# A change to a kernel

A Trainium2 kernel in raw Bass. Each change is traced through the code before it is run; then its result is given, and at the end why.

## The inputs

The reference program's inputs, by name, type and shape:

~~~text
L0_attn_a_x: float32 [4, 512, 128]
L0_attn_a_W: float32 [400, 128]
L0_attn_b_Wi: float32 [128, 128]
L0_attn_b_Wf: float32 [128, 128]
L0_attn_b_Wg: float32 [128, 128]
L0_attn_b_conv_i: float32 [128, 4]
L0_attn_b_conv_f: float32 [128, 4]
L0_attn_b_g_norm_weight: float32 [128]
L0_attn_b_Wo: float32 [128, 128]
L0_ffn_gate_w: float32 [8, 128]
L0_ffn_expert_bias: float32 [8]
L0_ffn_w1: float32 [8, 128, 352]
L0_ffn_w2: float32 [8, 352, 128]
L0_ffn_w3: float32 [8, 128, 352]
~~~

## The kernel

This version passes the check below. Parts that the changes do not touch are left out, as marked.

~~~python
from contextlib import ExitStack
import concourse.bass as bass
from concourse import mybir
F32 = mybir.dt.float32
BF16 = mybir.dt.bfloat16
I32 = mybir.dt.int32
U32 = mybir.dt.uint32
ALU = mybir.AluOpType
ACT = mybir.ActivationFunctionType
AX = mybir.AxisListType
ADD, SUB, MUL = ALU.add, ALU.subtract, ALU.mult
P = 128
B, T, C = 4, 512, 128
NT = B * T // P
TB = T // P
H, HS = 16, 8
VW = HS + 1
GH = 4
NG = H // GH
GROUPS = B * NG
NE, HID = 8, 352
HC = [(0, 128), (128, 128), (256, 96)]
HP = P * len(HC)
TOPK = 2
HT = NT // 2
JOBS = 24
LN_EPS = 1e-5
LOG_EPS = 1e-7
CONV_K = 4
NEG = -1e30
OFF = [(i, j) for i in range(1, TB) for j in range(i)]
# ... lines 32 to 37 stand in the diff
        plan += [("diag", r), ("far", r), ("diag", r + 1), ("far", r + 1), ("mid", r)]
    return plan
PLAN = unit_plan()
def block_at(r, i, j):
    if i == j:
        return PLAN.index(("diag", r)), P * j
    if j == 1:
        return PLAN.index(("mid", r - r % 2)), 256 * (r % 2) + P * (i - 2)
    u = PLAN.index(("far", r))
    return (u, P * (i - 1)) if j == 0 else (u, 384)
def build(nc, x, W, Wi, Wf, Wg, conv_i, conv_f, gnw, Wo, gate_w, ebias, w1, w2, w3, out):
    x_rows = x.rearrange("b (t p) c -> p (b t) c", p=P)
    out_rows = out.rearrange("b (t p) c -> p (b t) c", p=P)
    xr = [nc.dram_tensor(f"routed_rows{hf}", [JOBS * P, C], F32, kind="Internal").ap() for hf in range(2)]
    parts_d = nc.dram_tensor("parts", [2, 2, H, 5, HS, T], BF16, kind="Internal").ap()
    gates_d = nc.dram_tensor("gates", [2, 2, H, 3, T], BF16, kind="Internal").ap()
    yr = [nc.dram_tensor(f"routed_out{hf}", [JOBS * P, C], F32, kind="Internal").ap() for hf in range(2)]
    with ExitStack() as ctx:
        def sb(name, shape, dt=F32):
            return ctx.enter_context(nc.sbuf_tensor(name, shape, dt))
        def sem(name):
            return ctx.enter_context(nc.semaphore(name))
        ps = ctx.enter_context(nc.psum_tensor("ps", [P, 8, 512], F32))
        ident = sb("ident", [P, P])
# ... lines 62 to 74 left out
        WT = sb("WT", [P, 3 * C + H])
# ... lines 76 to 99 left out
        s_xT = sem("s_xT")
# ... lines 101 to 103 left out
        def link(ins, who="dve"):
            count[who] += 1
            engine, done = own[who]
            ins.then_inc(done, 1)
            engine.wait_ge(done, count[who])
        def bc(ap, shape):
            return ap.to_broadcast(shape)
        def norm_tiles(hf, piece):
            return range(HT * hf, HT * hf + HT) if piece is None else range(HT * hf + 2 * piece, HT * hf + 2 * piece + 2)
        def norm_stats(n, hf, piece=None):
            v = nc.vector
            t = norm_tiles(hf, piece)
            for i in t:
                ins = v.bn_stats(st6[:, i, :], xt[:, i, :])
            link(ins)
            for i in t:
                ins = v.bn_aggr(mv[:, i, :], st6[:, i, :])
            if piece in (None, HT // 2 - 1):
                ins.then_inc(s_var, 1)
            elif piece == HT // 4 - 1:
                ins.then_inc(s_first_var, 1)
# ... lines 125 to 134 left out
        def norm_apply(n, hf, piece=None):
# ... lines 136 to 142 left out
            for i in norm_tiles(hf, piece):
                v.tensor_scalar(xh[:, i, :], xt[:, i, :], mv[:, i, 0:1], lnr[:, i:i + 1], SUB, MUL).then_inc(s_norm, 1)
        def turn_tensor(n, c, bank):
            pe = nc.tensor
            pe.wait_ge(s_norm, NT * n + 4 * c + 4)
            for k in range(4):
                i = 4 * c + k
                ins = pe.transpose(ps[:, bank, P * k:P * k + P], xh[:, i, :], ident[:, :])
            ins.then_inc(s_xTp, 1)
        def turn_scalar(n, c, bank):
            a = nc.scalar
            a.wait_ge(s_xTp, 4 * n + c + 1)
            a.activation(xT[:, 512 * c:512 * c + 512], ps[:, bank, :], ACT.Copy).then_inc(s_xT, 1)
# ... lines 156 to 168 left out
        first = sb("first", [P, NE])
# ... lines 170 to 172 left out
        slots = sb("slots", [P, 2, TOPK, HT], U32)
        jobf = sb("jobf", [P, JOBS])
        job_expert = sb("job_expert", [P, 2, JOBS], I32)
        room = sb("room", [P, (2 * B + B) * T])
        qk = room[:, 0:2 * B * T].rearrange("p (n b t) -> p n b t", n=2, b=B)
        GT = room[0:H, 2 * B * T:3 * B * T].rearrange("p (b t) -> p b t", b=B)
# ... lines 179 to 183 left out
        def asb(name, shape, dt=F32):
            return att.enter_context(nc.sbuf_tensor(name, shape, dt))
        Wrows = asb("Wrows", [P, 3, C])
        Wgr = asb("Wgr", [H, C])
        gwr = asb("gwr", [NE, C])
        PP = asb("PP", [P, 2, UNITS, 512])
        rest = asb("rest", [P, 2, T])
        mx = asb("mx", [P, B, 2])
        mxa = asb("mxa", [P, B, 2])
        fs = asb("fs", [P, B])
        feps = asb("feps", [P, B])
        va = asb("va", [P, NT, H, VW])
        z = asb("z", [P, NT, H])
        az = asb("az", [P, NT, H])
        lg = asb("lg", [P, NT, H])
        Gt = asb("Gt", [P, B, TB, H])
        Ct = asb("Ct", [P, B, TB, H])
        dec = asb("dec", [P, B, NOFF, H])
# ... lines 202 to 211 stand in the diff
        YS = asb("YS", [P, TB, H, VW])
        rn = asb("rn", [P, TB, H])
        s_wT = sem("s_wT")
        s_wTc = sem("s_wTc")
        s_qkp = sem("s_qkp")
        s_qk = sem("s_qk")
# ... lines 218 to 232 left out
        s_vp = sem("s_vp")
# ... lines 234 to 237 left out
        s_S = sem("s_S")
        s_A = sem("s_A")
        s_Q = sem("s_Q")
        s_D = sem("s_D")
        s_E = sem("s_E")
        s_PD = sem("s_PD")
        s_pv = sem("s_pv")
        s_Oo = sem("s_Oo")
        s_Od = sem("s_Od")
# ... lines 247 to 253 stand in the diff
        STORES = 16 * 10
        def proj_sync():
            sp = nc.sync
            for b in range(B):
                sp.dma_start(xt[:, TB * b:TB * b + TB, :], x_rows[:, TB * b:TB * b + TB, :]).then_inc(s_x, 16)
            sp.dma_start(Wrows[:, :, :], W[0:3 * C, :].rearrange("(n p) c -> p n c", p=P)).then_inc(s_w, 16)
            sp.dma_start(Wgr[:, :], W[3 * C:3 * C + H, :]).then_inc(s_w, 16)
            sp.dma_start(gwr[:, :], gate_w).then_inc(s_w, 16)
            sp.dma_start(ebt[:, :], ebias.partition_broadcast(P)).then_inc(s_eb, 16)
        def fill_sync():
            sp = nc.sync
            sp.wait_ge(s_const, 4)
            for t in (QS, KS):
                rows96 = t[72:96].rearrange("p s h t -> p (s h t)").bitcast(F32).rearrange("p (n c) -> p n c", c=C)
                sp.dma_start(rows96, bc(zeros[0:24, :].unsqueeze(1), [24, rows96.shape[1], C])).then_inc(s_fill, 16)
                gates = t[96:102].rearrange("p s h (n c) -> p (s h n) c", c=P)
                sp.dma_start(gates, bc(onesb[0:6, :].unsqueeze(1), [6, gates.shape[1], P])).then_inc(s_fill, 16)
        def clear_sync():
            sp = nc.sync
            sp.wait_ge(s_const, NCONST)
            for hf in range(2):
                sp.dma_start(xr[hf].rearrange("(p n) c -> p n c", p=P),
                             bc(zeros[:, :].unsqueeze(1), [P, JOBS, C])).then_inc(s_zero, 16)
        def stack_sync(n):
            sp, b, half, slot = nc.sync, n // 2, n % 2, n % 2
            if half == 0:
# ... lines 280 to 283 left out
                for which, pieces in ((0, 3), (1, 5)):
                    for k in range(pieces):
                        sp.dma_start(parts_d[b % 2, which, :, k, :, :], part[:, b % 2, which, k % 3, :]).then_inc(s_store, 16)
                sp.wait_ge(s_gpart, GPARTS * (b + 1))
                for n2 in range(2):
# ... lines 289 to 295 stand in the diff
                             parts_d[b % 2, 0, heads, 0:3, :, :].rearrange("h k d t -> (k d) h t")).then_inc(s_stack[slot], 16)
                sp.dma_start(KS[24 * k:24 * k + 24, slot, :, :],
                             parts_d[b % 2, 1, heads, k:k + 3, :, :].rearrange("h k d t -> (k d) h t")).then_inc(s_stack[slot], 16)
            if n >= 2:
                sp.wait_ge(s_D, 8 * (n - 1))
            sp.dma_start(QS[96:99, slot, :, :], gates_d[b % 2, 0, heads].rearrange("h k t -> k h t")).then_inc(s_stack[slot], 16)
            sp.dma_start(KS[99:102, slot, :, :], gates_d[b % 2, 1, heads].rearrange("h k t -> k h t")).then_inc(s_stack[slot], 16)
        def const_pool():
# ... lines 304 to 309 left out
            part1(ident, 0.0)
            triangle(ident, ALU.not_equal, 1.0, 0, [[-1, P]], 1)
# ... lines 312 to 316 left out
            g.memset(va[:, :, :, HS:VW], 1.0).then_inc(s_const, 1)
# ... lines 318 to 324 left out
            bound_pool(0)
            part1(trib, 1.0)
            triangle(trib, ALU.is_ge, 0.0, -1, [[1, P]], -1)
            g.iota(iom8[:, :], [[1, NE]], base=-8, channel_multiplier=0, allow_small_or_imprecise_dtypes=True).then_inc(s_const, 1)
            g.iota(iojob[:, :], [[1, JOBS]], base=0, channel_multiplier=0, allow_small_or_imprecise_dtypes=True).then_inc(s_const, 1)
# ... lines 330 to 336 stand in the diff
            g = nc.gpsimd
            g.wait_ge(s_mx, 4 * (hf + 1))
            b2 = slice(2 * hf, 2 * hf + 2)
            g.partition_all_reduce(mxa[:, b2, :].rearrange("p b n -> p (b n)"), mx[:, b2, :].rearrange("p b n -> p (b n)"),
                                   P, bass.bass_isa.ReduceOp.max).then_inc(s_mxa, 1)
        def weights_tensor():
# ... lines 343 to 345 left out
            for n in range(3):
                pe.transpose(ps[:, 7, P * n:P * n + P], Wrows[:, n, :], ident[:, :])
            pe.transpose(ps[:, 7, 3 * P:3 * P + H], Wgr[:, :], ident[0:H, 0:H])
            pe.transpose(ps[:, 7, 3 * P + H:3 * P + H + NE], gwr[:, :], ident[0:NE, 0:NE]).then_inc(s_wT, 1)
        def proj_tensor(b):
            pe = nc.tensor
            if b >= 2:
                pe.wait_ge(s_xT, b - 1)
            turn_tensor(0, b, b % 2)
            pe.wait_ge(s_xT, b + 1)
            if b == 0:
                pe.wait_ge(s_wTc, 2)
            for n in range(2):
                if b:
                    pe.wait_ge(s_qk, 2 * b - 1 + n)
                pe.matmul(ps[:, 2 + n, :], WT[:, C * n:C * n + C], xT[:, T * b:T * b + T],
# ... lines 362 to 364 left out
            for t in range(TB):
                i = TB * b + t
                ins = pe.matmul(ps[:, 4 + t // 2, 256 * (t % 2):256 * (t % 2) + C + H], xT[:, P * i:P * i + P],
                                WT[:, 2 * C:3 * C + H], start=True, stop=True)
            ins.then_inc(s_vzp, 1)
        def gates_tensor(hf):
# ... lines 371 to 375 left out
            for o, m in ((0, tri), (HT * H, ones)):
                ins = pe.matmul(ps[:, 6, o:o + HT * H], m[:, :], lg[:, HT * hf:HT * hf + HT, :].rearrange("p t h -> p (t h)"),
                                start=True, stop=True)
            ins.then_inc(s_gp, 1)
            pe.wait_ge(s_gt, hf + 1)
            for b in range(2 * hf, 2 * hf + 2):
# ... lines 382 to 385 left out
                for i in range(TB):
                    ins = pe.transpose(ps[0:H, 7, P * i:P * i + P], Gt[:, b, i, :], ident[:, :])
                ins.then_inc(s_gTp, 1)
        def proj_scalar(b):
            a = nc.scalar
            if b == 0:
                a.wait_ge(s_wT, 1)
                a.activation(WT[:, :], ps[:, 7, 0:3 * C + H], ACT.Copy).then_inc(s_wTc, 1)
                a.activation(gwT[:, :], ps[:, 7, 3 * C + H:3 * C + H + NE], ACT.Copy).then_inc(s_wTc, 1)
            turn_scalar(0, b, b % 2)
            for n in range(2):
                a.wait_ge(s_qkp, 2 * b + n + 1)
                a.activation(qk[:, n, b, :], ps[:, 2 + n, :], ACT.Copy).then_inc(s_qk, 1)
            a.wait_ge(s_vzp, b + 1)
            a.wait_ge(s_const, 6)
            for t in range(0, TB, 2):
                i = TB * b + t
                src = ps[:, 4 + t // 2, :].rearrange("p (n c) -> p n c", n=2)
                for k in range(2):
                    a.activation(va[:, i + k, :, 0:HS], src[:, k, 0:C].rearrange("p (h d) -> p h d", h=H), ACT.Copy)
                a.activation(z[:, i:i + 2, :], src[:, :, C:C + H], ACT.Copy).then_inc(s_vz, 1)
        def gates_scalar(hf):
# ... lines 408 to 411 left out
            link(a.activation(az[:, t], az[:, t], ACT.Exp, scale=-1.0), who="act")
            a.activation(az[:, t], az[:, t], ACT.Ln, bias=1.0).then_inc(s_l, 1)
        def decays_scalar(hf):
# ... lines 415 to 417 left out
            a.activation(dec[:, b2], dec[:, b2], ACT.Exp).then_inc(s_exp, 1)
            a.activation(rowf[:, b2, 1:TB, :], rowf[:, b2, 1:TB, :], ACT.Exp).then_inc(s_exp, 1)
        def gates_vector(hf):
# ... lines 421 to 426 left out
            own, whole = (ps[:, 6, o:o + HT * H].rearrange("p (b t h) -> p b t h", b=2, t=TB) for o in (0, HT * H))
# ... lines 428 to 434 left out
            for i in range(1, TB):
                v.tensor_tensor(dec[:, b2, n:n + i, :], bc(Ct[:, b2, i:i + 1, :], [P, 2, i, H]), Gt[:, b2, 0:i, :], SUB)
                n += i
            v.tensor_tensor(rowf[:, b2, 1:TB, :], Gt[:, b2, 1:TB, :], Ct[:, b2, 1:TB, :], SUB).then_inc(s_dif, 1)
        def gate_rows_vector(b):
            v = nc.vector
            v.wait_ge(s_gTp, b + 1)
            v.tensor_copy(GT[:, b, :], ps[0:H, 7, :]).then_inc(s_gT, 1)
# ... lines 443 to 448 left out
        def bound_scale_vector(hf):
# ... lines 450 to 452 left out
            link(v.tensor_scalar(mxa[:, b2, :], mxa[:, b2, :], 1e-8, None, MUL))
            link(v.tensor_tensor(fs[:, b2], mxa[:, b2, 0], mxa[:, b2, 1], MUL))
            link(v.tensor_scalar(fs[:, b2], fs[:, b2], 1e-20, 1e30, ALU.max, ALU.min))
            link(v.reciprocal(fs[:, b2], fs[:, b2]))
            link(v.tensor_scalar(fs[:, b2], fs[:, b2], 1.25, 1.0, MUL, ALU.min))
            v.tensor_scalar(feps[:, b2], fs[:, b2], LOG_EPS, None, MUL).then_inc(s_fs, 1)
        def parts_vector(b, step):
            v = nc.vector
            pt = part[:, b % 2]
            done, gdone = PARTS * b, GPARTS * b
            if step == 0:
                if b >= 2:
                    v.wait_ge(s_store, STORES * (b - 1))
                v.tensor_scalar(qk[:, 0, b, :], qk[:, 0, b, :], fs[:, b:b + 1], None, MUL).then_inc(s_part, 1)
            elif step == 1:
                v.wait_ge(s_part, done + 1)
                for n in range(2):
                    v.tensor_copy(pt[:, n, 0, :], qk[:, n, b, :]).then_inc(s_part, 1)
            elif step == 2:
                v.wait_ge(s_part, done + 3)
                for n in range(2):
                    v.tensor_tensor(rest[:, n, :], qk[:, n, b, :], pt[:, n, 0, :], SUB).then_inc(s_part, 1)
            elif step == 3:
                v.wait_ge(s_part, done + 5)
                for n in range(2):
                    v.tensor_copy(pt[:, n, 1, :], rest[:, n, :]).then_inc(s_part, 1)
            elif step == 4:
                v.wait_ge(s_part, done + 7)
                for n in range(2):
                    v.tensor_tensor(pt[:, n, 2, :], rest[:, n, :], pt[:, n, 1, :], SUB).then_inc(s_part, 1)
            elif step == 5:
                if b:
                    v.wait_ge(s_store, STORES * b)
                v.wait_ge(s_gT, b + 1)
                v.tensor_copy(gp[:, 0, 0, :], GT[:, b, :]).then_inc(s_gpart, 1)
            elif step == 6:
                v.wait_ge(s_gpart, gdone + 1)
                v.tensor_tensor(gr[:, :], GT[:, b, :], gp[:, 0, 0, :], SUB).then_inc(s_gpart, 1)
            elif step == 7:
                v.wait_ge(s_gpart, gdone + 2)
                v.tensor_copy(gp[:, 0, 1, :], gr[:, :]).then_inc(s_gpart, 1)
            elif step == 8:
                v.wait_ge(s_gpart, gdone + 3)
                v.tensor_tensor(gp[:, 0, 2, :], gr[:, :], gp[:, 0, 1, :], SUB).then_inc(s_gpart, 1)
            elif step == 9:
                v.wait_ge(s_gpart, gdone + 4)
                v.tensor_scalar(gp[:, 1, :, :], gp[:, 0, :, :], -1.0, None, MUL).then_inc(s_gpart, 1)
        def decayed_pool(b, n):
            g = nc.gpsimd
            if n == 0:
# ... lines 503 to 588 stand in the diff
            pe.wait_ge(s_gT, B)
            pe.wait_ge(s_vz, 2 * B)
            pe.wait_ge(s_zb, 2)
# ... lines 592 to 602 stand in the diff
            v.wait_ge(s_vz, 2 * B)
# ... lines 604 to 627 stand in the diff
                return
            v.wait_ge(s_Y, 2 * G + 1)
            link(v.tensor_copy(YS[:, 0, hs, :], turned[:, 0]))
            v.tensor_tensor(YS[:, 1:TB, hs, :], turned[:, 1:4], tmp[:], ADD).then_inc(s_Y, 1)
            v.wait_ge(s_Y, 2 * G + 2)
            if g == NG - 1:
                link(v.reciprocal(rn[:, :, :], YS[:, :, :, HS]))
                link(v.tensor_tensor(YS[:, :, :, 0:HS], YS[:, :, :, 0:HS], bc(rn[:, :, :].unsqueeze(3), [P, TB, H, HS]), MUL))
# ... lines 636 to 659 stand in the diff
                a.activation(OT[:, 3:7, :].rearrange("p k t -> p (k t)"), ps[:, BK_DIA, :], ACT.Copy).then_inc(s_Od, 1)
            else:
                a.activation(OT[:, 0:3, :].rearrange("p k t -> p (k t)"), ps[:, BK_OFF, P:512], ACT.Copy).then_inc(s_Oo, 1)
        def heads_scalar():
# ... lines 664 to 682 stand in the diff
                for r in range(GH):
# ... lines 684 to 695 stand in the diff
        rowsT = sb("rowsT", [P, 2, P])
        silu = sb("silu", [P, 2, HP])
        hid = sb("hid", [P, 2, HP])
        ysb = sb("ysb", [P, 4, C])
        wj = sb("wj", [P, 4, 2, HP])
        s_ww = sem("s_ww")
        s_lgp = sem("s_lgp")
        s_rd = sem("s_rd")
# ... lines 704 to 708 left out
        s_rk = sem("s_rk")
# ... lines 710 to 721 left out
        s_gat = [sem(f"s_gat{k}") for k in range(B)]
        s_xm = sem("s_xm")
        PJ = JOBS // 4
        def weights_sync():
            sp = nc.sync
            sp.wait_ge(s_part, PARTS * B)
            sp.wait_ge(s_gpart, GPARTS * B)
            sp.dma_start(w13[:, :, 0, 0:HID], w1.rearrange("e c h -> c e h")).then_inc(s_ww, 16)
            sp.dma_start(w13[:, :, 1, 0:HID], w3.rearrange("e c h -> c e h")).then_inc(s_ww, 16)
# ... lines 731 to 737 stand in the diff
            return ps[:, BK_T if m == 0 else 4, :]
        def prepare_tensor(m, stage, U=None):
# ... lines 740 to 747 stand in the diff
                if m == 2:
                    pe.wait_ge(s_xT, 12)
                turn_tensor(n, 2 * hf, BK_T if m == 0 else 4)
            if stage == "turn1":
                pe.wait_ge(s_xT, first_turn + 1)
                turn_tensor(n, 2 * hf + 1, BK_T if m == 0 else 4)
            if stage == "logits":
                pe.wait_ge(s_xT, first_turn + 2)
                for i in range(HT):
                    ii = HT * hf + i
                    ins = pe.matmul(prep_bank(m)[:, NE * i:NE * i + NE], xT[:, P * ii:P * ii + P], gwT[:, :], start=True, stop=True)
                ins.then_inc(s_lgp, 1)
            if stage == "ranks":
                pe.wait_ge(s_M, m + 1)
                pe.wait_ge(s_const, NCONST)
                flat = chosen[:].rearrange("p t e -> p (t e)")
                pe.matmul(prep_bank(m)[:, 0:64], trib[:, :], flat, start=True, stop=True)
                pe.matmul(prep_bank(m)[:, 64:128], onesb[:, :], flat, start=True, stop=True).then_inc(s_rank, 1)
        def prepare_heads_tensor(U):
# ... lines 767 to 775 stand in the diff
            if stage in ("turn0", "turn1"):
                turn_scalar(n, 2 * hf + int(stage[-1]), BK_T if m == 0 else 4)
            if stage == "exp":
                a.wait_ge(s_rd, m + 1)
                a.activation(L8[:], L8[:], ACT.Exp).then_inc(s_re, 1)
        def stages_at(places, s):
            return [stage for stage, place in places.items() if place == s]
        def prepare_vector(m, stage):
# ... lines 784 to 786 left out
            def e8(ap):
                return bc(ap.unsqueeze(2), [P, HT, NE])
            def iom():
                return bc(iom8[:, :].unsqueeze(1), [P, HT, NE])
# ... lines 791 to 800 left out
            if stage == "softmax":
# ... lines 802 to 807 left out
                v.tensor_tensor(L8[:], lgt, e8(m1[:, :]), SUB).then_inc(s_rd, 1)
            if stage == "top":
# ... lines 810 to 812 left out
                link(v.tensor_tensor(L8[:], L8[:], e8(m1[:, :]), MUL))
                link(v.tensor_tensor(V8[:], L8[:], bc(ebt[:, :].unsqueeze(1), [P, HT, NE]), ADD))
            for k in range(TOPK):
                if stage != ("first", "second")[k]:
# ... lines 817 to 819 left out
                link(v.tensor_tensor(Q8[:], Q8[:], iom(), MUL))
                link(v.tensor_reduce(m2[:, :], Q8[:], AX.X, ALU.min))
                link(v.tensor_tensor(oh[:, k], iom(), e8(m2[:, :]), ALU.is_equal))
                if k == 0:
                    link(v.scalar_tensor_tensor(V8[:], oh[:, 0], NEG, V8[:], MUL, ADD))
                else:
                    v.tensor_tensor(chosen[:], oh[:, 0], oh[:, 1], ADD).then_inc(s_M, 1)
                link(v.tensor_tensor(Q8[:], oh[:, k], L8[:], MUL))
                link(v.tensor_reduce(wts[:, k, :], Q8[:], AX.X, ADD))
            if stage == "slots":
# ... lines 830 to 833 left out
                v.tensor_copy(totE[:], tot).then_inc(s_rk, 1)
                v.wait_ge(s_rk, m + 1)
                link(v.tensor_tensor_scan(cumE[:].rearrange("p e t -> p (e t)"), carry1[:].rearrange("p e t -> p (e t)"),
                                          totE[:].rearrange("p e t -> p (e t)"), 0.0, MUL, ADD))
                link(v.tensor_tensor(cmp16[:], bc(cumE[:, :, HT - 1:HT], [P, NE, HT]), bc(io128[:, :].unsqueeze(1), [P, NE, HT]), ALU.is_gt))
                link(v.tensor_reduce(tiles[:, :], cmp16[:], AX.X, ADD))
                link(v.tensor_tensor_scan(ends[:, :], ones[:, 0:NE], tiles[:, :], 0.0, MUL, ADD))
                link(v.tensor_tensor(first[:, :], ends[:, :], tiles[:, :], SUB))
                link(v.tensor_scalar(first[:, :], first[:, :], float(P), None, MUL))
                link(v.tensor_tensor(cumE[:], cumE[:], totE[:], SUB))
                link(v.tensor_tensor(cumE[:], cumE[:], bc(first[:, :].unsqueeze(2), [P, NE, HT]), ADD))
                link(v.tensor_tensor(base[:], base[:], cumE[:].rearrange("p e t -> p t e"), ADD))
            if stage == "experts":
                for k in range(TOPK):
                    link(v.tensor_tensor(Q8[:], oh[:, k], base[:], MUL))
# ... lines 849 to 851 left out
                link(v.tensor_copy(slots[:, hf], slotf[:]))
                link(v.tensor_tensor(cmpj[:], bc(iojob[:, :].unsqueeze(2), [P, JOBS, NE]), bc(ends[:, :].unsqueeze(1), [P, JOBS, NE]), ALU.is_ge))
# ... lines 854 to 856 left out
            if stage == "scale":
                for k in range(TOPK):
                    v.tensor_tensor(xs[k][:, ht, :], xh[:, ht, :], bc(wts[:, k, :].unsqueeze(2), [P, HT, C]), MUL).then_inc(s_slot, 1)
        def pad_pool():
            g = nc.gpsimd
# ... lines 862 to 874 stand in the diff
        def scatters_pool(m, rows=range(TOPK * HT)):
            for r in rows:
                scatter_pool(m, r)
        def scatter_pool(m, r):
            g, hf = nc.gpsimd, m % 2
            k, i = divmod(r, HT)
# ... lines 881 to 885 left out
            g.indirect_dma_start(xr[hf], bass.IndirectOffsetOnAxis(ap=slots[:, hf, k, i:i + 1], axis=0),
                                 xs[k][:, HT * hf + i, :], None).then_inc(s_scat[hf], 16)
        def gather_pool(m):
# ... lines 889 to 891 left out
            for i in range(HT):
                for k in range(TOPK):
                    g.indirect_dma_start(xs[k][:, HT * hf + i, :], None, yr[hf],
                                         bass.IndirectOffsetOnAxis(ap=slots[:, hf, k, i:i + 1], axis=0)).then_inc(s_gat[2 * hf + i // TB], 16)
# ... lines 896 to 934 left out
        def jobs_tensor(m):
# ... lines 936 to 940 left out
            def turn(q, k):
# ... lines 942 to 945 left out
                pe.transpose(ps[:, 5 + k % 2, 0:P], rows[:, k, :], ident[:, :]).then_inc(s_rTp, 1)
            def up(q, k):
# ... lines 948 to 952 left out
                for w in range(2):
                    for c in range(len(HC)):
                        ins = pe.matmul(ps[:, 2 * (k % 2) + w, P * c:P * c + P],
                                        wj[:, k, w, P * c:P * c + P], rowsT[:, k % 2, :],
                                        start=True, stop=True)
                    ins.then_inc(s_AB, 1)
            def down(q, k):
# ... lines 960 to 964 left out
                for c, (h0, hw) in enumerate(HC):
                    ins = pe.matmul(ps[:, 7, 0:P], hid[0:hw, k % 2, P * c:P * c + P], w2s[0:hw, bass.ds(e, 1), c, :].squeeze(1),
                                    start=(c == 0), stop=(c == len(HC) - 1))
                ins.then_inc(s_yp, 1)
            def step(q, k, s):
                for stage in stages_at(IN_JOBS, s) if hf == 0 else []:
# ... lines 971 to 973 left out
                if s is None or s < JOBS - 1:
                    turn(*after(q, k))
# ... lines 976 to 979 left out
            turn(0, 0)
            looped(pe, step, 1 if hf else LO, PJ - 2 if m == 1 else PJ - 1, JOBS)
        def jobs_scalar(m):
            a, hf = nc.scalar, m % 2
            def take_rows(q, k):
# ... lines 985 to 988 left out
                a.activation(rowsT[:, k % 2, :], ps[:, 5 + k % 2, 0:P], ACT.Copy).then_inc(s_rT, 1)
            def gate(q, k):
# ... lines 991 to 994 left out
                a.activation(silu[:, k % 2, :], ps[:, 2 * (k % 2), 0:HP], ACT.Silu).then_inc(s_silu, 1)
            def take_out(q, k):
# ... lines 997 to 1000 left out
                a.activation(ysb[:, k, :], ps[:, 7, 0:P], ACT.Copy).then_inc(s_y, 1)
            def step(q, k, s):
                for stage in stages_at(IN_JOBS, s) if hf == 0 else []:
                    prepare_scalar(m + 1, stage)
# ... lines 1005 to 1014 left out
        def jobs_vector(m):
# ... lines 1016 to 1024 left out
            def mix(q, k):
# ... lines 1026 to 1030 left out
                v.tensor_tensor(hid[:, k % 2, :], silu[:, k % 2, :], ps[:, 2 * (k % 2) + 1, 0:HP], MUL).then_inc(s_hid, 1)
            def step(q, k, s):
# ... lines 1033 to 1035 left out
                for stage in stages_at(IN_JOBS, s) if hf == 0 else []:
# ... lines 1037 to 1062 left out
        msq = sb("msq", [P, B, TB])
        rms = sb("rms", [P, B, TB])
# ... lines 1065 to 1078 left out
        def rec_sync():
            sp = nc.sync
            for k, w in enumerate((Wf, Wi, Wg)):
                sp.dma_start(win[:, k, :], w).then_inc(s_wh, 16)
            sp.dma_start(wout[:, :], Wo).then_inc(s_wh, 16)
            for k, w in enumerate((conv_f, conv_i)):
                sp.dma_start(cw[:, k, :, :].rearrange("p c n -> p (c n)"), w.rearrange("c n -> (c n)").partition_broadcast(P)).then_inc(s_wh, 16)
            sp.dma_start(gn[:, :], gnw.rearrange("(d a) -> d a", a=1)).then_inc(s_wh, 16)
        def taps_pool():
            g = nc.gpsimd
            g.wait_ge(s_wh, 16 * 7)
            for k in range(2):
                for tap in range(CONV_K):
                    g.tensor_tensor(wtap[:, k, tap, :], win[:, k, :], cw[:, k, :, tap], MUL).then_inc(s_wtap, 1)
        def raw_bank(b, k):
            return ps[:, 5 * (b % 2) + k, :]
        REC_T = 4
        def turn_rec_tensor(b):
            pe = nc.tensor
            if b:
                pe.wait_ge(s_xT, 8 + b)
            else:
                pe.wait_ge(s_rk, 2)
# ... lines 1102 to 1105 left out
        def project_part_tensor(b, k):
            pe = nc.tensor
            if k == 0:
                pe.wait_ge(s_xT, 8 + b + 1)
# ... lines 1110 to 1117 left out
            for d in range(CONV_K):
                ins = pe.matmul(raw_bank(b, k)[:, d:T], wtap[:, k, CONV_K - 1 - d, :], xT[:, T * b:T * b + T - d],
                                start=(d == 0), stop=(d == CONV_K - 1))
            ins.then_inc(s_raw, 1)
        def finish_tensor(b):
# ... lines 1123 to 1127 left out
            for t in range(TB):
                ins = pe.matmul(raw_bank(b, 0)[:, t:t + 1], osq[:, b % 2, P * t:P * t + P], ones[:, 0:1], start=True, stop=True)
            ins.then_inc(s_ho, 1)
        def sigmoids_scalar(b):
# ... lines 1132 to 1136 left out
            a.activation(sg[:, b % 2, 1, :], raw_bank(b, 0), ACT.Sigmoid, scale=-1.0).then_inc(s_sig, 1)
# ... lines 1138 to 1142 left out
        def squares_scalar(b):
# ... lines 1144 to 1147 left out
            a.activation(osq[:, b % 2, :], rec[:, b % 2, :], ACT.Square).then_inc(s_osq, 1)
# ... lines 1149 to 1154 left out
        def recur_vector(b):
            v = nc.vector
            v.wait_ge(s_sig, 4 * b + 3)
            link(v.tensor_tensor(gi[:, b % 2, :], raw_bank(b, 1), sg[:, b % 2, 2, :], MUL))
            v.tensor_tensor(gi[:, b % 2, :], gi[:, b % 2, :], sg[:, b % 2, 1, :], MUL).then_inc(s_gi, 1)
# ... lines 1160 to 1163 left out
            v.tensor_tensor_scan(rec[:, b % 2, :], sg[:, b % 2, 0, :], gi[:, b % 2, :], 0.0, MUL, ADD).then_inc(s_rec, 1)
            v.wait_ge(s_sig, 4 * b + 4)
            v.scalar_tensor_tensor(gg[:, b % 2, :], raw_bank(b, 2), gn[:, 0:1], sg[:, b % 2, 3, :], MUL, MUL).then_inc(s_gg, 1)
        def output_vector(b):
            v = nc.vector
            v.wait_ge(s_ho, b + 1)
            v.tensor_scalar(msq[:, b, :], raw_bank(b, 0)[:, 0:TB], 1.0 / C, LN_EPS, MUL, ADD).then_inc(s_ms, 1)
            v.wait_ge(s_rt, b + 1)
            v.wait_ge(s_osb, b + 1)
            for t in range(TB):
                i = TB * b + t
                v.scalar_tensor_tensor(xt[:, i, :], osb[:, b % 2, P * t:P * t + P], rms[:, b, t:t + 1], xt[:, i, :], MUL, ADD).then_inc(s_xr, 1)
        def product_pool(b):
# ... lines 1177 to 1181 left out
            g.tensor_tensor(og[:, b % 2, :], rec[:, b % 2, :], gg[:, b % 2, :], MUL).then_inc(s_og, 1)
# ... lines 1183 to 1186 left out
        block = ctx.enter_context(nc.Block())
        @block.sync
        def _(sp):
# ... lines 1190 to 1192 left out
            for n in range(2 * B):
# ... lines 1194 to 1197 left out
            sp.wait_ge(s_xa, B)
# ... lines 1199 to 1202 left out
            for b in range(B):
                sp.wait_ge(s_xm, B + b + 1)
                sp.dma_start(out_rows[:, TB * b:TB * b + TB, :], xt[:, TB * b:TB * b + TB, :]).then_inc(s_out, 16)
            sp.wait_ge(s_out, 16 * B)
        @block.gpsimd
# ... lines 1208 to 1236 left out
        @block.scalar
        def _(a):
# ... lines 1239 to 1258 left out
            prepare_scalar(2, "turn0")
            prepare_scalar(2, "turn1")
            prepare_scalar(2, "exp")
# ... lines 1262 to 1267 left out
        @block.tensor
        def _(pe):
# ... lines 1270 to 1287 left out
            prepare_tensor(2, "turn0")
            prepare_tensor(2, "turn1")
            prepare_tensor(2, "logits")
            project_tensor(3, (0,))
            prepare_tensor(2, "ranks")
# ... lines 1293 to 1295 left out
            pe.wait_ge(s_ms, B)
            pe.wait_ge(s_osb, B)
            jobs_tensor(2)
            jobs_tensor(3)
        @block.vector
        def _(v):
# ... lines 1302 to 1307 left out
            for k in range(5):
                parts_vector(0, k)
# ... lines 1310 to 1312 left out
            for k in range(5, 10):
                parts_vector(0, k)
# ... lines 1315 to 1332 left out
            for stage in ("softmax", "top", "first", "second", "slots", "experts", "scale"):
# ... lines 1334 to 1344 left out
def kernel(**inputs):
# ... lines 1346 to 1351 left out
    for name in _INS:
        a = _np.ascontiguousarray(inputs[name])
        arrays[f"in_{name}_dram"] = a
        args.append(nc.dram_tensor(f"in_{name}_dram", a.shape, _mybir.dt.from_np(a.dtype), kind="ExternalInput").ap())
# ... lines 1356 to 1359 left out
~~~

## The check

Each version is built for the chip and then run in the instruction-level simulator with its race detector on. The run must end, and the outputs must be finite and agree with the reference within bounds. A version can fail by a data race, a semaphore race, a deadlock, NaN or inf, wrong values, a read of memory that it has not written, or a refusal by the build. The simulator fills memory that was never written with NaN and refuses most reads of bytes that still belong to an earlier tile.

## Change 1, to the kernel above

~~~diff
--- before.py
+++ after.py
@@ -32,6 +32,7 @@
 PAIR = {ij: n for n, ij in enumerate(OFF + [(j, j) for j in range(TB)])}
 NOFF = len(OFF)
 UNITS = 10
+PAIRS = UNITS // 2
 def unit_plan():
     plan = []
     for r in range(0, GH, 2):
@@ -202,10 +203,10 @@
         rowf = asb("rowf", [P, B, TB, H])
         gp = asb("gp", [H, 2, 3, T], BF16)
         gr = asb("gr", [H, T])
-        vp = asb("vp", [P, 2, len(PAIR), H, VW])
+        vp = asb("vp", [P, 2, NOFF, H, VW])
         QS = asb("QS", [102, 2, 8, T], BF16)
         KS = asb("KS", [102, 2, 8, T], BF16)
-        A = asb("A", [P, 4, 512])
+        A = asb("A", [P, 3, 1024])
         E = asb("E", [P, 4, 512])
         OT = asb("OT", [P, 7, P])
         tmp = asb("tmp", [P, 3, GH, VW])
@@ -247,7 +248,7 @@
         s_OT = sem("s_OT")
         s_Y = sem("s_Y")
         s_xa = sem("s_xa")
-        BK_S, BK_D, BK_OFF, BK_DIA, BK_T = 0, 3, 5, 6, 7
+        BK_S, BK_D, BK_OFF, BK_DIA, BK_T = 0, 4, 5, 6, 7
         NCONST = 13
         PARTS, GPARTS = 9, 5
         STACKS = 16 * 8
@@ -289,7 +290,7 @@
                     sp.dma_start(gates_d[b % 2, n2], gp[:, n2, :, :]).then_inc(s_store, 16)
                 sp.wait_ge(s_store, STORES * (b + 1))
             if n >= 2:
-                sp.wait_ge(s_S, UNITS * 2 * (n - 1))
+                sp.wait_ge(s_S, PAIRS * 2 * (n - 1))
             heads = slice(8 * half, 8 * half + 8)
             for k in range(3):
                 sp.dma_start(QS[24 * k:24 * k + 24, slot, :, :],
@@ -330,7 +331,7 @@
             g.iota(io128[:, :], [[P, HT]], base=0, channel_multiplier=0, allow_small_or_imprecise_dtypes=True).then_inc(s_const, 1)
             part1(carry1, 1.0)
             g.memset(carry1[:, :, 0:1], 0.0).then_inc(s_const, 1)
-            for n in range(len(PAIR)):
+            for n in range(NOFF):
                 decayed_pool(0, n)
             bound_pool(1)
         def bound_pool(hf):
@@ -503,86 +504,89 @@
                 g.wait_ge(s_exp, 2 * (b // 2) + 2)
                 g.wait_ge(s_vz, 2 * b + 2)
                 if b >= 2:
-                    g.wait_ge(s_pv, UNITS * NG * (b - 1))
-            j = (OFF + [(k, k) for k in range(TB)])[n][1]
-            if n < NOFF:
-                g.tensor_tensor(vp[:, b % 2, n, :, :], va[:, TB * b + j, :, :],
-                                bc(dec[:, b, n, :].unsqueeze(2), [P, H, VW]), MUL).then_inc(s_vp, 1)
-            else:
-                g.tensor_copy(vp[:, b % 2, n, :, :], va[:, TB * b + j, :, :]).then_inc(s_vp, 1)
-        LAG = 4
-        LAST = UNITS * (GROUPS + 2) + LAG + 4
-        def at(U, offset, stage, width=1):
-            G, n = divmod(U - offset, UNITS)
-            if 0 <= G < GROUPS and n < width:
-                stage(G, n)
-        def scores_tensor(G, u):
+                    g.wait_ge(s_pv, 2 * NG * (b - 1))
+            j = OFF[n][1]
+            g.tensor_tensor(vp[:, b % 2, n, :, :], va[:, TB * b + j, :, :],
+                            bc(dec[:, b, n, :].unsqueeze(2), [P, H, VW]), MUL).then_inc(s_vp, 1)
+        AT_OFF, AT_DIA = PAIRS + 3, PAIRS + 4
+        AT_TAKE_OFF, AT_TAKE_DIA = PAIRS + 2, PAIRS + 3
+        AT_TURN_OFF, AT_TURN_DIA = 2 * PAIRS + 1, 2 * PAIRS + 2
+        LAST = PAIRS * (GROUPS + 1) + 4
+        def at(U, offset, stage):
+            G, n = divmod(U - offset, PAIRS)
+            if 0 <= G < GROUPS and n == 0:
+                stage(G)
+        def heads_of(p):
+            return [PLAN[u][1] for u in (2 * p, 2 * p + 1) if PLAN[u][0] == "diag"]
+        def scores_tensor(G, p):
             pe = nc.tensor
             b, g = divmod(G, NG)
             n, half = 2 * b + g // 2, g % 2
             slot = n % 2
-            kind, r = PLAN[u]
-            U = UNITS * G + u
-            if u == 0 and half == 0:
+            U = PAIRS * G + p
+            if p == 0 and half == 0:
                 pe.wait_ge(s_stack[slot], STACKS * (b + 1))
-            if U >= 3:
-                pe.wait_ge(s_A, U - 2)
-            bank = ps[:, BK_S + U % 3, :]
-            def block(col, width, r, j, t0):
+            if U >= 2:
+                pe.wait_ge(s_A, U - 1)
+            for u in (2 * p, 2 * p + 1):
+                kind, r = PLAN[u]
+                bank = ps[:, BK_S + 2 * (U % 2) + u % 2, :]
+                def block(col, width, r, j, t0):
+                    h = 4 * half + r
+                    return pe.matmul(bank[:, col:col + width], KS[0:96, slot, h, P * j:P * j + P],
+                                     QS[0:96, slot, h, t0:t0 + width], start=True, stop=True)
+                if kind == "diag":
+                    for j in range(TB):
+                        ins = block(P * j, P, r, j, P * j)
+                elif kind == "far":
+                    block(0, 384, r, 0, P)
+                    ins = block(384, P, r, 2, 3 * P)
+                else:
+                    block(0, 256, r, 1, 2 * P)
+                    ins = block(256, 256, r + 1, 1, 2 * P)
+            ins.then_inc(s_S, 1)
+            for r in heads_of(p):
+                hh = GH * G + r
+                if hh:
+                    pe.wait_ge(s_E, hh)
                 h = 4 * half + r
-                return pe.matmul(bank[:, col:col + width], KS[0:96, slot, h, P * j:P * j + P],
-                                 QS[0:96, slot, h, t0:t0 + width], start=True, stop=True)
-            if kind == "diag":
-                for j in range(TB):
-                    ins = block(P * j, P, r, j, P * j)
-            elif kind == "far":
-                block(0, 384, r, 0, P)
-                ins = block(384, P, r, 2, 3 * P)
-            else:
-                block(0, 256, r, 1, 2 * P)
-                ins = block(256, 256, r + 1, 1, 2 * P)
-            ins.then_inc(s_S, 1)
-            if kind == "diag":
-                hh = GH * G + r
-                if hh >= 2:
-                    pe.wait_ge(s_E, hh - 1)
-                h = 4 * half + r
-                dst = ps[:, BK_D + hh % 2, :]
+                dst = ps[:, BK_D, :]
                 for j in range(TB):
                     pe.matmul(dst[:, P * j:P * j + P], KS[96:102, slot, h, P * j:P * j + P], QS[96:102, slot, h, P * j:P * j + P],
                               start=(j == 0), stop=False, skip_group_check=True)
                 pe.matmul(dst, identb[:, :], negmask[:, :, :].rearrange("p j t -> p (j t)"), start=False, stop=True,
                           skip_group_check=True).then_inc(s_D, 1)
-        def sums_tensor(G, n):
+        def off_sums_tensor(G):
             pe = nc.tensor
             b, g = divmod(G, NG)
-            i, j = (OFF + [(k, k) for k in range(TB)])[n]
-            if n == 0:
-                pe.wait_ge(s_vp, len(PAIR) * (b + 1))
-                pe.wait_ge(s_Q, UNITS * (G + 1))
-                if G:
-                    pe.wait_ge(s_Oo, G)
-            if n == NOFF:
-                pe.wait_ge(s_PD, GH * (G + 1))
-                if G:
-                    pe.wait_ge(s_Od, G)
-            bank = BK_OFF if i != j else BK_DIA
-            for r in range(GH):
-                u, col = block_at(r, i, j)
-                ins = pe.matmul(ps[32 * r:32 * r + VW, bank, P * i:P * i + P], vp[:, b % 2, n, GH * g + r, :],
-                                PP[:, G % 2, u, col:col + P], start=(n in (0, NOFF)), stop=False, skip_group_check=True)
+            pe.wait_ge(s_vp, NOFF * (b + 1))
+            pe.wait_ge(s_Q, PAIRS * (G + 1))
+            if G:
+                pe.wait_ge(s_Y, 2 * G - 1)
+            for n, (i, j) in enumerate(OFF):
+                for r in range(GH):
+                    u, col = block_at(r, i, j)
+                    ins = pe.matmul(ps[32 * r:32 * r + VW, BK_OFF, P * i:P * i + P], vp[:, b % 2, n, GH * g + r, :],
+                                    PP[:, G % 2, u, col:col + P], start=(n == 0), stop=False, skip_group_check=True)
+            ins.then_inc(s_pv, 1)
+        def diagonal_sums_tensor(G):
+            pe = nc.tensor
+            b, g = divmod(G, NG)
+            pe.wait_ge(s_PD, GH * (G + 1))
+            if G:
+                pe.wait_ge(s_Y, 2 * G)
+            for j in range(TB):
+                for r in range(GH):
+                    u, col = block_at(r, j, j)
+                    ins = pe.matmul(ps[32 * r:32 * r + VW, BK_DIA, P * j:P * j + P], va[:, TB * b + j, GH * g + r, :],
+                                    PP[:, G % 2, u, col:col + P], start=(j == 0), stop=False, skip_group_check=True)
             ins.then_inc(s_pv, 1)
         def turn_sums_tensor(G, part2):
             pe = nc.tensor
-            if part2:
-                pe.wait_ge(s_Y, 2 * G + 1)
-                pe.wait_ge(s_Od, G + 1)
-            else:
-                pe.wait_ge(s_Oo, G + 1)
-                if G:
-                    pe.wait_ge(s_Y, 2 * G)
+            pe.wait_ge(s_Od if part2 else s_Oo, G + 1)
+            bank = BK_DIA if part2 else BK_OFF
             for k in range(4) if part2 else range(3):
-                ins = pe.transpose(ps[:, BK_T, P * k:P * k + P], OT[:, (3 if part2 else 0) + k, :], ident[:, :])
+                ins = pe.transpose(ps[:, bank, P * k:P * k + P], OT[:, (3 if part2 else 0) + k, :], ident[:, :])
             ins.then_inc(s_OT, 1)
         def heads_tensor():
             pe = nc.tensor
@@ -592,11 +596,12 @@
             pe.wait_ge(s_fill, 64)
             pe.wait_ge(s_const, 8)
             for U in range(LAST):
-                if U < UNITS * GROUPS:
-                    scores_tensor(*divmod(U, UNITS))
-                at(U, UNITS + LAG, lambda G, n: sums_tensor(G, n), UNITS)
-                at(U, 2 * UNITS + LAG, lambda G, n: turn_sums_tensor(G, False))
-                at(U, 2 * UNITS + LAG + 4, lambda G, n: turn_sums_tensor(G, True))
+                if U < PAIRS * GROUPS:
+                    scores_tensor(*divmod(U, PAIRS))
+                at(U, AT_OFF, off_sums_tensor)
+                at(U, AT_DIA, diagonal_sums_tensor)
+                at(U, AT_TURN_OFF, lambda G: turn_sums_tensor(G, False))
+                at(U, AT_TURN_DIA, lambda G: turn_sums_tensor(G, True))
                 prepare_heads_tensor(U)
         def heads_vector():
             v = nc.vector
@@ -604,24 +609,25 @@
             for k in (BK_OFF, BK_DIA):
                 v.memset(ps[:, k, :], 0.0).then_inc(s_zb, 1)
             for U in range(LAST):
-                if U < UNITS * GROUPS:
+                if U < PAIRS * GROUPS:
                     v.wait_ge(s_S, U + 1)
-                    if U >= 4:
-                        v.wait_ge(s_Q, U - 3)
-                    v.tensor_scalar(A[:, U % 4, :].bitcast(I32), ps[:, BK_S + U % 3, :].bitcast(I32),
+                    if U >= 3:
+                        v.wait_ge(s_Q, U - 2)
+                    bank = BK_S + 2 * (U % 2)
+                    v.tensor_scalar(A[:, U % 3, :].bitcast(I32), ps[:, bank:bank + 2, :].rearrange("p k t -> p (k t)").bitcast(I32),
                                     0x7fffffff, None, ALU.bitwise_and).then_inc(s_A, 1)
-                at(U, 2 * UNITS + LAG + 1, lambda G, n: combine_vector(G, False))
-                at(U, 2 * UNITS + LAG + 5, lambda G, n: combine_vector(G, True))
-                b, k = divmod(U, UNITS * NG)
-                if b + 1 < B and k % 2 == 0 and k < 20:
-                    parts_vector(b + 1, k // 2)
+                at(U, AT_TURN_OFF, lambda G: combine_vector(G, False))
+                at(U, AT_TURN_DIA, lambda G: combine_vector(G, True))
+                b, k = divmod(U, PAIRS * NG)
+                if b + 1 < B and k < 10:
+                    parts_vector(b + 1, k)
                 for stage in stages_at(IN_HEADS, U):
                     prepare_vector(0, stage)
         def combine_vector(G, part2):
             v = nc.vector
             b, g = divmod(G, NG)
             v.wait_ge(s_OT, 2 * G + 1 + part2)
-            turned = ps[:, BK_T, :].rearrange("p (k r c) -> p k r c", r=GH, c=32)[:, :, :, 0:VW]
+            turned = ps[:, BK_DIA if part2 else BK_OFF, :].rearrange("p (k r c) -> p k r c", r=GH, c=32)[:, :, :, 0:VW]
             hs = slice(GH * g, GH * g + GH)
             if not part2:
                 v.tensor_tensor(tmp[:], turned[:, 0:3], bc(rowf[:, b, 1:TB, hs].unsqueeze(3), [P, 3, GH, VW]), MUL).then_inc(s_Y, 1)
@@ -636,24 +642,24 @@
                 xb = xt[:, TB * b:TB * b + TB, :].rearrange("p t (h d) -> p t h d", h=H)
                 v.tensor_tensor(xb, xb, YS[:, :, :, 0:HS], ADD).then_inc(s_xa, 1)
                 v.wait_ge(s_xa, b + 1)
-        def square_scalar(G, u):
+        def square_scalar(G, p):
             a = nc.scalar
-            b = G // NG
-            U = UNITS * G + u
+            U = PAIRS * G + p
             a.wait_ge(s_A, U + 1)
-            if G >= 2 and u == 0:
-                a.wait_ge(s_pv, UNITS * (G - 1))
-            a.activation(PP[:, G % 2, u, :], A[:, U % 4, :], ACT.Square, bias=feps[:, b:b + 1]).then_inc(s_Q, 1)
+            if G >= 2 and p == 0:
+                a.wait_ge(s_pv, 2 * (G - 1))
+            a.activation(PP[:, G % 2, 2 * p:2 * p + 2, :].rearrange("p k t -> p (k t)"), A[:, U % 3, :], ACT.Square,
+                         bias=feps[:, G // NG:G // NG + 1]).then_inc(s_Q, 1)
         def gate_scalar(G, r):
             a = nc.scalar
             hh = GH * G + r
             a.wait_ge(s_D, hh + 1)
             if hh >= 4:
                 a.wait_ge(s_PD, hh - 3)
-            a.activation(E[:, hh % 4, :], ps[:, BK_D + hh % 2, :], ACT.Exp).then_inc(s_E, 1)
+            a.activation(E[:, hh % 4, :], ps[:, BK_D, :], ACT.Exp).then_inc(s_E, 1)
         def take_sums_scalar(G, diagonal):
             a = nc.scalar
-            a.wait_ge(s_pv, UNITS * G + (UNITS if diagonal else NOFF))
+            a.wait_ge(s_pv, 2 * G + 1 + diagonal)
             if G:
                 a.wait_ge(s_OT, 2 * G - 1 + diagonal)
             if diagonal:
@@ -664,19 +670,19 @@
             a = nc.scalar
             a.wait_ge(s_fs, 2)
             for U in range(LAST):
-                for stage in stages_at(IN_HEADS, U + 2):
-                    if stage != "exp":
-                        prepare_scalar(0, stage)
                 for stage in stages_at(IN_HEADS, U):
                     if stage == "exp":
                         prepare_scalar(0, stage)
-                at(U, 2 * UNITS + LAG - 4, lambda G, n: take_sums_scalar(G, False))
-                if U < UNITS * GROUPS:
-                    G, u = divmod(U, UNITS)
-                    if PLAN[u][0] == "diag":
-                        gate_scalar(G, PLAN[u][1])
-                    square_scalar(G, u)
-                at(U, 2 * UNITS + LAG, lambda G, n: take_sums_scalar(G, True))
+                if U < PAIRS * GROUPS:
+                    G, p = divmod(U, PAIRS)
+                    for r in heads_of(p):
+                        gate_scalar(G, r)
+                    square_scalar(G, p)
+                at(U, AT_TAKE_OFF, lambda G: take_sums_scalar(G, False))
+                at(U, AT_TAKE_DIA, lambda G: take_sums_scalar(G, True))
+                for stage in stages_at(IN_HEADS, U + 1):
+                    if stage != "exp":
+                        prepare_scalar(0, stage)
         def heads_pool():
             g = nc.gpsimd
             for G in range(GROUPS):
@@ -684,12 +690,12 @@
                     u = PLAN.index(("diag", r))
                     hh = GH * G + r
                     g.wait_ge(s_E, hh + 1)
-                    g.wait_ge(s_Q, UNITS * G + u + 1)
+                    g.wait_ge(s_Q, PAIRS * G + u // 2 + 1)
                     w = PP[:, G % 2, u, :]
                     g.tensor_tensor(w, w, E[:, hh % 4, :], MUL).then_inc(s_PD, 1)
-                    prepare_heads_pool(UNITS * G + u)
+                    prepare_heads_pool(hh)
                     n = GH * (G % NG) + r - GH - 2
-                    if 0 <= n < len(PAIR) and G // NG + 1 < B:
+                    if 0 <= n < NOFF and G // NG + 1 < B:
                         decayed_pool(G // NG + 1, n)
         att.close()
         rows = sb("rows", [P, 4, C])
@@ -731,7 +737,7 @@
             sp.wait_ge(s_store, STORES * B)
             for k, (h0, hw) in enumerate(HC):
                 sp.dma_start(w2s[0:hw, :, k, :], w2[:, h0:h0 + hw, :].rearrange("e p c -> p e c")).then_inc(s_ww, 16)
-        IN_HEADS = {'stats0': 62, 'stats1': 64, 'stats2': 100, 'stats3': 101, 'apply0': 92, 'apply1': 93, 'apply2': 109, 'apply3': 110, 'turn0': 102, 'turn1': 112, 'logits': 120, 'softmax': 121, 'exp': 122, 'top': 124, 'first': 127, 'second': 129, 'ranks': 131, 'slots': 132, 'experts': 134, 'scale': 135}
+        IN_HEADS = {'stats0': 27, 'stats1': 28, 'stats2': 47, 'stats3': 48, 'apply0': 49, 'apply1': 49, 'apply2': 52, 'apply3': 52, 'turn0': 53, 'turn1': 54, 'logits': 58, 'softmax': 59, 'exp': 60, 'top': 61, 'first': 62, 'second': 63, 'ranks': 64, 'slots': 65, 'experts': 66, 'scale': 67}
         IN_JOBS = {'stats': 0, 'apply': 2, 'turn0': 4, 'turn1': 5, 'logits': 6, 'softmax': 6, 'exp': 7, 'top': 8, 'first': 9, 'second': 10, 'ranks': 12, 'slots': 12, 'experts': 13, 'scale': 14}
         LO = 4
         def prep_bank(m):
@@ -740,8 +746,6 @@
             pe = nc.tensor
             n, hf = 1 + 2 * (m // 2), m % 2
             first_turn = 4 * n + 2 * hf
-            if m == 0 and stage in ("turn0", "turn1", "logits", "ranks"):
-                pe.wait_ge(s_Y, 2 * ((U - 2 * UNITS - LAG - 5) // UNITS + 1))
             if stage == "turn0":
                 if m:
                     pe.wait_ge(s_rk, m)
@@ -767,9 +771,6 @@
             for stage, place in IN_HEADS.items():
                 if U == place:
                     prepare_tensor(0, stage, U)
-            for place, sem_, c in ((IN_HEADS["turn0"] + 1, s_xT, 5), (IN_HEADS["turn1"] + 1, s_xT, 6), (123, s_rd, 1), (133, s_rk, 1)):
-                if U == place:
-                    nc.tensor.wait_ge(sem_, c)
         def prepare_scalar(m, stage):
             a = nc.scalar
             n, hf = 1 + 2 * (m // 2), m % 2
@@ -862,13 +863,13 @@
             g.wait_ge(s_part, PARTS * B)
             g.wait_ge(s_gpart, GPARTS * B)
             g.memset(w13[:, :, :, HID:HP], 0.0).then_inc(s_pad, 1)
-        def prepare_heads_pool(U):
-            if U == UNITS * 7:
+        def prepare_heads_pool(hh):
+            if hh == GH * 7:
                 norm_root(1, 0, 0)
-            if U == UNITS * 10 + 2:
+            if hh == GH * 10:
                 norm_root(1, 0, 1)
-            if U >= UNITS * 13 + 7:
-                turn = GH * (U // UNITS - 13) + [u for u in range(UNITS) if PLAN[u][0] == "diag"].index(U % UNITS) - 3
+            turn = hh - GH * 13 - 3
+            if turn >= 0:
                 done = [2, 2, 2, 1, 1, 1, 1, 1, 1, 0, 0, 0]
                 for r in range(sum(done[:turn]), sum(done[:turn + 1])):
                     scatter_pool(0, r)
~~~

### Trace

1. The hunks in order.
 - `PAIRS = 5`.
 - `vp` goes from 10 to 6 entries per slot, and `A` from `[P,4,512]` to `[P,3,1024]`.
 - `BK_D` goes from 3 to 4.
 - The `stack_sync` wait uses `PAIRS`. Pool builds only `NOFF` products.
 - `scores_tensor` handles two units in banks 0-1 or 2-3, with D in bank 4 alone.
 - The sums split in two, and the diagonal one reads `va` directly.
 - `turn_sums_tensor` writes back into BK_OFF/BK_DIA.
 - Vector masks two banks at once and combines from banks 5/6. Scalar squares 1024 columns.
 - The waits on `s_pv`, `s_Q` and `s_Y` are recounted.
 - The scalar loop is reordered, the IN_HEADS places are new, and four PE waits and one `s_Y` wait are removed.
 - Pool hooks are counted by `hh`.

2. Space. `vp` shrinks from 2·10·16·17·4 = 21760 to 13056 bytes. `A` grows from 8192 to 12288. The net is -4608 bytes.

3. Score banks. PLAN is d0 f0 | d1 f1 | mid d2 | f2 d3 | f3 mid, so `heads_of` gives [0],[1],[2],[3],[]. PE at U waits `s_A >= U-1`, so pair U-2, the last user of the same two banks, has been read. For U=2 that is `s_A >= 1`, which is pair 0. Vector reads `ps[:, bank:bank+2, :]`; the Trainium skill's advanced-details page allows one instruction over several PSUM banks. `A[:, U % 3]` waits `s_Q >= U-2`: at U=3, pair 0 is squared. At U=79 the wait is 77, which is pair 76. Both close.

4. Bank 3 is now used at U=1; its last user was the q/k projection. Before heads, PE waits `s_vz, 2*B`. Scalar issues the q/k copies ahead of the z copy that increments `s_vz`, and the skill calls ScalarE's queue strict FIFO with completion increments on the instruction. The DVE reads of bank 6 come before the memset and `s_zb`. Closed.

5. D bank 4. Head hh waits `s_E >= hh`, so the Exp of hh-1 has read the bank. `E[:, hh % 4]` still waits `s_PD >= hh-3`. Closed.

6. Does the transpose into BK_OFF spoil the sums?
 - `off_sums(G)` waits `s_Y >= 2G-1`, which is `tmp` of G-1 written and the turned data read.
 - `diagonal_sums(G)` waits `2G`, which is the add of G-1.
 - The turn waits `s_Oo`/`s_Od >= G+1`, so scalar has read the bank.
 - The first matmul of each quadrant r has `start=True` and clears the bits over bank × quadrant. The columns of i=2,3 then overwrite at their first block and add afterwards, which is the PSUM page's rule.

7. Rows 32r+17 to 32r+31 are not written by the sums, yet `take_sums_scalar` copies all 128 partitions. Are they NaN? They start as zero from `v.memset(ps[:, k, :], 0.0)`, waited by `s_zb, 2`. Later they hold the previous group's transposes, which are finite. After the next transpose they become columns c >= 17, which `[:, :, :, 0:VW]` drops. A finite value against identity zeros adds nothing elsewhere. Closed.

8. Diagonal sums read `va` with its ones column. Values: `s_vz, 2*B`. Ones: Pool's `va` memset increments `s_const`, scalar needed `s_const, 6` before writing `va`, and PE waits 8. Whether that memset is among the first eight rests partly on left-out lines, but it is issued before `bound_pool(0)` and before the last of the 13 increments. Nothing rewrites `va` during heads.

9. Counts. `s_pv` is 2 per group: off G gives 2G+1, diagonal 2G+2. `take_sums` waits `2G+1+diagonal`. OT reuse waits `s_OT >= 2G-1+diagonal`. `square_scalar(G,0)` waits `2(G-1)`, so group G-2 has released `PP[:, G%2]`. `decayed_pool(b,0)` waits `8(b-1)`, all of b-2. `s_vp` is 6 per b: n = 4(G%4)+r-6 reaches 0..5 at in-batch heads 6 to 11, so six are made. For stacks, n=2 waits `s_S >= 10`, which is groups 0 and 1, and `s_D >= 8`.

10. Deadlock, steady state.
 - Scalar at 5G+7 does gate and square, then `take_off(G)`, needing PE's off sums at 5G+8.
 - PE's scores there need `s_A >= 5G+7` and `s_E >= 4(G+1)+3`. The gate of that last head, (G+1,2), sits at scalar 5G+7 before the take.
 - The off sums need `s_Q >= 5G+5` and `s_Y >= 2G-1`. The latter is vector 5G+6, fed by PE's turn at 5G+6 and scalar's take at 5G+2.
 - The diagonal at 5G+9 needs `s_PD >= 4G+4`, which Pool gets from squares up to 5G+3, and `s_Y >= 2G` from vector 5G+7.
 - `take_dia` at scalar 5G+8 follows its gate (G+1,3), which PE 5G+10 needs.
 - No cycle. The last turn is at 75+12 = 87 < LAST = 89.

11. Vector's parts. Batch b+1 takes steps at U=20b..20b+9. Step 5 for batch 3, at U=45, needs `STORES*3`, which are batch 2's stores; sync issues them at n=4 after n=3's `s_S >= 20`. It is not held by U=45. PE needs batch 3 at U=60.

12. Preparation.
 - `s_xa` for b=0 comes with the combine of G=3 at U=27, before stats0 in the same trip. For b=1 it is U=47, then stats2.
 - Pool roots sit at hh=28 and hh=40. Root 40 needs `s_Q >= 51`, hence A(50).
 - Could apply0 at vector 49 wait for it and block A(50)? The wait is in left-out lines, but in the passing version apply0 stood at 92 while the second root needed A(102), so apply0 can only need the first root. That is hh=28, at pair 35, after stats1 at 28. apply2 at 52 follows A(50) and A(51). Closed.

13. turn0: scalar, at the end of trip 52, waits on PE's trip 53. PE's `s_E >= 43` is already met by scalar 52. `take_off(9)` precedes it on scalar and the off sums precede turn0 on PE, the same order. turn1: scalar end of 53, PE 54, `take_dia(9)` and the diagonal sums first on both. Logits 58, softmax 59, exp at the start of scalar 60, top 61, second 63, ranks 64, slots 65: each consumer is no earlier than its producer. Scale at 67 precedes Pool's first scatter at hh=55, pair 68.

14. The removed waits protected bank 7 from the turned sums. Those now live in banks 5/6, so bank 7 belongs to preparation alone. turn1 still waits `s_xT` 5, logits 6, ranks `s_M`.

15. After heads, banks 5/6 are last read by vector's combine, which precedes `s_xa`. The waits at the start of `jobs_tensor` are left out, so their transitive cover cannot be read fully. `sp.wait_ge(s_xa, B)` is printed on the sync queue.

16. Weighing. No certain fault is found. The riskiest new access is the transpose into the open sum banks; `pe.wait_ge(s_Od if part2 else s_Oo, G + 1)` and the `s_Y` waits in the two sums close it. What remains is left-out code. The forecast is a pass.

Verdict before the run: it passes the check (chance of passing: 83 in 100).

### Result

The version passed the check. It also gave the right result on a Trainium2 chip.

## Why change 1 passed

A near version deadlocked:

~~~text
DeadlockException: Deadlock detected!
simulate(): machine quiescent with 16 timeline(s) still parked — deadlock:
  Core 0: ACT waits for PE, PE waits for ACT.
  The program has branches, so an instruction said to be still to come may never run.
  Core 0: ACT is stuck at I-1903 (Activation, kernel.py:156): s_xTp (Sem113) is 4 and must be >= 5. PE I-4212 (Matmult, kernel.py:151) would add 1, but comes 33 instructions after I-4176, where PE is stuck; 11 more instructions would add to it.
[cut]
~~~

From that version to this one:

~~~diff
--- before.py
+++ after.py
@@ -671,7 +671,4 @@
             a.wait_ge(s_fs, 2)
             for U in range(LAST):
-                for stage in stages_at(IN_HEADS, U + 1):
-                    if stage != "exp":
-                        prepare_scalar(0, stage)
                 for stage in stages_at(IN_HEADS, U):
                     if stage == "exp":
@@ -684,4 +681,7 @@
                 at(U, AT_TAKE_OFF, lambda G: take_sums_scalar(G, False))
                 at(U, AT_TAKE_DIA, lambda G: take_sums_scalar(G, True))
+                for stage in stages_at(IN_HEADS, U + 1):
+                    if stage != "exp":
+                        prepare_scalar(0, stage)
         def heads_pool():
             g = nc.gpsimd
~~~

The place most easily broken is the order inside `heads_scalar`. `turn0` has place 53, so Scalar waits for its transposes in its trip 52, while PE issues them in its trip 53, after `scores_tensor`. That trip holds head 43, and with the single bank `BK_D` it carries `pe.wait_ge(s_E, hh)`, so `s_E >= 43`. The 43rd Exp, head 42, belongs to Scalar's trip 52. In this version `gate_scalar` runs first and `stages_at(IN_HEADS, U + 1)` comes last, so PE is released.

The near version put that loop at the top of the trip. Its message shows ACT stuck with `s_xTp` 4, needing 5, and PE waiting for ACT. 4 is the count of the first four turns; 5 is `4 * n + c + 1` for n = 1, c = 0. PE's stuck instruction, I-4176, is not named; likely it is the `s_E` wait. From there 5 D matmuls, 24 off-diagonal matmuls and 4 transposes make 33, the distance in the message, if waits are not counted.

The deciding rule comes from the code and, for in-order ScalarE work, a skill page: a blocked wait holds every later Exp.

The trace in hindsight. The forecast was right. Step 13 decided it: "PE's `s_E >= 43` is already met by scalar 52".

False steps:
- Step 2: "2·10·16·17·4 = 21760 to 13056 bytes". `VW = HS + 1` is 9, so `vp` goes from 11520 to 6912 bytes. With `A` growing by 4096, the net is -512, not "-4608".
- Step 7: "Rows 32r+17 to 32r+31" and "c >= 17". The rows are 32r+9 to 32r+31, the columns c >= 9; the argument stands.

Steps 8, 12 and 15 rested on left-out lines: the place of the `va` memset's increment, what `apply0` waits for, and the start of `jobs_tensor`. The pass settles these for the simulator's check, and the chip run gave the right result.

To carry over. When a loop is re-paced and a double-buffered PSUM bank becomes single, check for each cross-engine wait issued a trip early whether the producer must first pass a wait that only later work of the same waiting engine can meet.
